# A change to a kernel

A Trainium2 kernel in raw Bass. Each change is traced through the code before it is run; then its result is given, and at the end why.

## The inputs

The reference program's inputs, by name, type and shape:

~~~text
x: float32 [8, 512, 512]
ctx_1024: float32 [8, 120, 512]
g_xattn: float32 [1]
g_ffn: float32 [1]
L0_xattn_Wq: float32 [512, 512]
L0_xattn_bq: float32 [512]
L0_xattn_Wk: float32 [512, 512]
L0_xattn_bk: float32 [512]
L0_xattn_Wv: float32 [512, 512]
L0_xattn_bv: float32 [512]
L0_xattn_We: float32 [8, 512, 512]
L0_xattn_be: float32 [8, 512]
L0_xattn_Wo: float32 [512, 512]
L0_xattn_bo: float32 [512]
L0_ffn_w_gate: float32 [512, 8]
L0_ffn_w_expert: float32 [512, 512]
L0_ffn_b_expert: float32 [512]
~~~

## The kernel

This version passes the check below. Parts that the changes do not touch are left out, as marked.

~~~python
from contextlib import ExitStack
import concourse.bass as bass
from concourse import mybir
F32 = mybir.dt.float32
F32R = mybir.dt.float32r
F16 = mybir.dt.float16
BF16 = mybir.dt.bfloat16
U32 = mybir.dt.uint32
ALU = mybir.AluOpType
ACT = mybir.ActivationFunctionType
AX = mybir.AxisListType
P = 128
B, S, D = 8, 512, 512
SK = 120
H, DK = 16, 32
NE = 8
CAP = 100
NT = S // P
NK = D // P
# ... lines 20 to 25 left out
FFN_SCALE = 64.0
# ... lines 27 to 29 left out
NX = 4
# ... lines 31 to 35 left out
def build(nc, x, ctx, g_xattn, g_ffn, Wq, bq, Wk, bk, Wv, bv, We, be, Wo, bo, w_gate, w_expert, b_expert, out):
# ... lines 37 to 41 left out
    with ExitStack() as st:
        def sb(name, shape, dt):
            return st.enter_context(nc.sbuf_tensor(name, shape, dt))
        def sem(name):
            return st.enter_context(nc.semaphore(name))
        xb = sb("xb", [P, NX, NT, D], F32)
        wqT_hi = sb("wqT_hi", [P, NK, D], F16)
        wqT_lo = sb("wqT_lo", [P, NK, D], F16)
# ... lines 50 to 56 left out
        ident = sb("ident", [P, P], F32)
# ... lines 58 to 68 left out
        route_hi = sb("route_hi", [P, 2, NK, DK], F16)
        route_lo = sb("route_lo", [P, 2, NK, DK], F16)
# ... lines 71 to 76 left out
        bias_unit = sb("bias_unit", [P, 3 * NK], F32)
        gates = sb("gates", [P, 2], F32)
        tanh_g = sb("tanh_g", [P, 2], F32)
        mix_scale = sb("mix_scale", [P, 1], F32)
        neg_half = sb("neg_half", [P, NT], F32)
        ones_col = sb("ones_col", [P, 1], F32)
        place_iota = sb("place_iota", [P, CAP], F32)
# ... lines 84 to 94 stand in the diff
        veps = sb("veps", [P, 3, NT], F32)
        rstd = sb("rstd", [P, 4, NT], F32)
        with ExitStack() as pro:
            def pb(name, shape, dt):
                return pro.enter_context(nc.sbuf_tensor(name, shape, dt))
            raw = [pb(f"raw{i}", [P, NK, D], F32) for i in range(3)]
            w_sum = pb("w_sum", [P, NK, D], F32)
            woT = pb("woT", [P, NK, D], F32)
            be_sb = pb("be_sb", [NE, D], F32)
            bo_bc = pb("bo_bc", [P, D], F32)
# ... lines 105 to 107 left out
        rows = sb("rows", [CAP, NE, D], F32)
        attn_hi = sb("attn_hi", [P, NK, S], F16)
        attn_lo = sb("attn_lo", [P, NK, S], F16)
# ... lines 111 to 113 left out
        with ExitStack() as pro:
            ctx_raw = pb("ctx_raw", [SK, B, D], F32)
            ctxT_hi = pb("ctxT_hi", [P, NK, B * SK], F16)
# ... lines 117 to 124 left out
        q_lo = sb("q_lo", [P, NK, S], F16)
        q_stack = sb("q_stack", [P, HJ, NK, S], F16)
        neg_max = sb("neg_max", [P, NT, NK, HJ], F32)
        shift = sb("shift", [H, S], F16)
# ... lines 129 to 140 left out
        place_hot = sb("place_hot", [P, NT, CAP], F32)
        token = sb("token", [P, NT], F32)
        entry = sb("entry", [P, NT, NW, NE], F32)
        row_n = xb[0:CAP, (B - 3) % NX, :, :]
        last_coef = sb("last_coef", [P, NT], F32)
        far = sb("far", [CAP, NE], F32)
# ... lines 147 to 152 stand in the diff
        pair_b = (g1_b, g0_b)
        s_const = sem("s_const")
        s_bqk = sem("s_bqk")
        s_gates = sem("s_gates")
        s_set = sem("s_set")
        s_setv = sem("s_setv")
# ... lines 159 to 162 left out
        s_pt = sem("s_pt")
        s_pa = sem("s_pa")
        s_pv = sem("s_pv")
        s_ws = sem("s_ws")
        s_kst = sem("s_kst")
        s_x = [sem(f"s_xload{i}") for i in range(NX)]
# ... lines 169 to 206 left out
        s_x2n = sem("s_x2n")
# ... lines 208 to 227 left out
        s_en = sem("s_en")
        s_tb = sem("s_tb")
        s_tab = sem("s_tab")
# ... lines 231 to 238 stand in the diff
        s_ga = [sem(f"s_ga{e}") for e in range(NE)]
        s_txn = sem("s_txn")
        s_tt = sem("s_tt")
# ... lines 242 to 246 left out
        s_x2h = sem("s_x2h")
        s_x2l = sem("s_x2l")
        s_lm = sem("s_lm")
# ... lines 250 to 256 stand in the diff
            n_dve = sum(u["dve"] is not None for u in units) + (dve is not None)
            done = ([(s_pa, n_act)] if act else []) + ([(s_pv, n_dve)] if dve else [])
            i = len(units)
            if late:
                bank = (4, 5, 5, 4, 7)[i - late[0]]
                before = next(u["done"] for u in reversed(units) if u["bank_no"] == bank)
            else:
                bank, before = i % 8, units[i - 8]["done"] if i >= 8 else []
            units.append(dict(pe=pe, needs=list(needs), free=before, bank=ps[:, bank, :], bank_no=bank,
                              act=act, dve=dve, done=done))
            made[name] = done
        def needs_of(*names):
            return [w for n in names for w in made[n]]
# ... lines 270 to 273 left out
        def pair_evac(hi, lo, view, scale):
            return dict(act=lambda e, b: e.activation(hi, view(b), ACT.Copy, scale=scale),
                        dve=lambda e, b: e.scalar_tensor_tensor(out=lo, in0=view(b), scalar=scale,
                                                                in1=hi, op0=ALU.mult, op1=ALU.subtract))
        def turn(src_of, n, cols, rows):
# ... lines 279 to 307 left out
        def products3(e, out_, a, b):
            steps = [(k, pa, pb_) for k in range(NK) for pa, pb_ in ((0, 0), (0, 1), (1, 0))]
# ... lines 310 to 374 left out
        def mix_units():
            def row(e, b):
# ... lines 377 to 465 left out
        def _(e):
            def load(dst, src, s):
                e.dma_start(dst, src).then_inc(s, 16)
            def w_view(w):
                return w.rearrange("(t p) d -> p t d", p=P)
            def load_tiles(n, w):
                for i in range(NK):
                    load(slots[slot_of[n]][:, i, :], w[i * P:(i + 1) * P, :], s_wt[n][i])
            load(bias_rows[0:NK, :], bq.rearrange("(t p) -> t p", p=P), s_bqk)
            load(bias_rows[NK:2 * NK, :], bk.rearrange("(t p) -> t p", p=P), s_bqk)
            load(bias_rows[2 * NK:3 * NK, :], bo.rearrange("(t p) -> t p", p=P), s_bqk)
            load_tiles("wkT", Wk)
            for b_ in range(B):
                load(ctx_raw[:, b_, :], ctx[b_], s_ctx[b_])
            load(gates[:, 0:1], g_xattn.partition_broadcast(P), s_gates)
            load(gates[:, 1:2], g_ffn.partition_broadcast(P), s_gates)
            load_tiles("wvT", Wv)
            load_tiles("wqT", Wq)
# ... lines 484 to 491 stand in the diff
            load(xb[:, 0, :, :], x_rows[0], s_x[0])
            for ex in range(NE):
# ... lines 494 to 502 left out
                load(slots[slot], w_view(We[ex]), s_raw[slot])
                if ex == 2:
                    load(xb[:, 1, :, :], x_rows[1], s_x[1])
            e.wait_ge(s_ws, 5)
            load(xb[:, 2, :, :], x_rows[2], s_x[2])
            first_units_over(e)
            for r in range(-1, B):
                if ok(r + 1):
                    slot = (r + 1) % 2
                    e.wait_ge(s_sc, 4 * max(0, r))
                    load(k_stack[0:3 * DK, slot, :, :], k_scratch[r + 1], s_ks[slot])
# ... lines 514 to 542 left out
        def _(e):
            def mm(out_, a, b, start=True, stop=True, **kw):
                return e.matmul(out_, a, b, start=start, stop=stop, **kw)
            def prepare(_, i):
# ... lines 547 to 549 left out
                u["pe"](e, u["bank"]).then_inc(s_pt, 1)
            for i in range(N_FIRST):
                prepare(0, i)
            e.wait_ge(s_set, SET)
            def parts3(bank, a_hi, a_lo, b_hi, b_lo, hi_wait=None, lo_wait=None, steps_of=slice(None)):
                steps = [(a_hi(k), b(k), hi_wait, k) for k in range(NK) for b in (b_hi, b_lo)]
                steps += [(a_lo(k), b_hi(k), lo_wait, k) for k in range(NK)]
                for i, (a, b, wait, k) in list(enumerate(steps))[steps_of]:
# ... lines 558 to 561 left out
            def x_turn(b, t):
# ... lines 563 to 565 left out
                if t in (0, 2):
                    if ok(b - 2):
                        e.wait_ge(s_x1, 4 * (b - 2) + 3 + t // 2)
                    elif ok(b - 1):
                        e.wait_ge(s_qhi, 4 * b)
                        e.wait_ge(s_qlo, 4 * b)
                        for s_, n in made[("mix", NK - 1)]:
# ... lines 573 to 576 left out
                for k in range(NK):
                    ins = e.transpose(x_bank(t)[:, k * P:(k + 1) * P], xn[:, t, k * P:(k + 1) * P], ident[:, :])
                ins.then_inc(s_xt, 1)
            def scores(b, g):
                if g == 0:
                    e.wait_ge(s_setv, SETV)
                    e.wait_ge(s_set, SET + 2)
# ... lines 584 to 588 left out
                else:
                    e.wait_ge(s_ex, 4 * b + g)
                for j in range(HJ):
# ... lines 592 to 598 stand in the diff
                        prologue_over(e)
                    e.wait_ge(s_lraw, b)
                    e.wait_ge(s_sh, b + 1)
                for j in range(HJ):
                    row = slice(j * DK, (j + 1) * DK)
# ... lines 604 to 609 stand in the diff
                    row = slice(j * DK, (j + 1) * DK)
# ... lines 611 to 616 stand in the diff
                    e.wait_ge(s_xhi, 4 * 1 + 3)
                    e.wait_ge(s_xlo, 4 * 1 + 3)
                    for s_, n in made["wog"]:
                        e.wait_ge(s_, n)
                    for k in range(NK):
                        for o in range(NK):
                            ins = mm(g0_b[:, k * NE:(k + 1) * NE], w_sum[:, o, k * P:(k + 1) * P],
                                     wog[:, o, NE:2 * NE], start=(o == 0), stop=(o == NK - 1))
                    ins.then_inc(s_mg, 1)
            def x2_turn(b, t):
                e.wait_ge(s_x2n, t + 1)
                tail_bank_free(e, "x2", t)
                for k in range(NK):
                    ins = e.transpose(tail_bank("x2", t)[:, k * P:(k + 1) * P], xn[:, t, k * P:(k + 1) * P],
                                      ident[:, :])
                ins.then_inc(s_x2t, 1)
            def route3(bank, part, hi, lo):
                for i, (w, a) in enumerate(((route_hi, hi), (route_lo, hi), (route_hi, lo))):
                    for k in range(NK):
                        ins = mm(bank[k * DK:(k + 1) * DK, :], w[:, part, k, :], a[:, k, :], start=(i == 0), stop=(i == 2))
# ... lines 637 to 675 left out
            def max_scores(b, g):
# ... lines 677 to 681 left out
                for t in range(NT):
                    for j in range(HJ):
                        row = slice(j * DK, (j + 1) * DK)
                        ins = mm(quad[:, j, t * SK:(t + 1) * SK], q_hi[row, g, t * P:(t + 1) * P], k_hi[row, b, g, :])
                ins.then_inc(s_ms, 1)
            def spread_rden(b, g):
                bank = (den_b, num_b)[g % 2]
# ... lines 689 to 696 left out
                mm(bank, head_sel[:, g, :], rden_both[:, :]).then_inc(s_bc, 1)
# ... lines 698 to 726 left out
            def places(b, _):
# ... lines 728 to 734 left out
                bank = places_bank(b)[:, 0:NT * NE]
# ... lines 736 to 738 left out
            def table_rows(b, _):
# ... lines 740 to 753 left out
            run([-1], [
# ... lines 755 to 757 left out
                late_unit(4), (x_turn, 2, 0), (scores, 1, 0),
            ])
            run(range(0, B - 1), [
                (x_turn, 1, 1), (x_turn, 1, 2), (scores, 0, 1), (values, 0, 0), (x_turn, 1, 3),
                (scores, 0, 2), (values, 0, 1), (gate_mix, 0, 0), (scores, 0, 3), (route_x, 1, 0), (q_tile, 1, 0),
                (values, 0, 2), (max_scores, 1, 0), (values, 0, 3),
                (q_tile, 1, 1), (table_rows, -2, 0), (q_tile, 1, 2), (max_scores, 1, 1),
                (spread_rden, 0, 0), (spread_rden, 0, 1), (q_begin, 1, 3), (spread_rden, 0, 2), (spread_rden, 0, 3),
                (q_end, 1, 3),
                (mix_high, 0, 0), (max_scores, 1, 2), (mix_low, 0, 0), (places, -1, 0), (mix_high, 0, 1),
                (max_scores, 1, 3), (mix_low, 0, 1), (route_attn, 0, 0), (mix_high, 0, 2), (max_turn, 1, 0),
                (mix_low, 0, 2), (logits, 0, 0), (mix_high, 0, 3), (x_turn, 2, 0), (scores, 1, 0), (mix_low, 0, 3),
            ])
            def row_turn(_, x_):
                e.wait_ge(s_txn, x_ + 1)
                tail_bank_free(e, "row", x_)
                for k in range(NK):
                    ins = e.transpose(tail_bank("row", x_)[:, k * P:k * P + CAP], row_n[:, x_ % 4, k * P:(k + 1) * P],
# ... lines 776 to 792 stand in the diff
                if x_ >= 4:
                    e.wait_ge(s_to, x_ - 3)
                tok = slice((x_ % 4) * P, (x_ % 4 + 1) * P)
                expert3(quad[:, x_ % 4, :], lambda k: xnT_hi[:, k, tok], lambda k: xnT_lo[:, k, tok]).then_inc(s_tmm, 1)
            def last_product(_, t):
                e.wait_ge(s_x2h, t + 1)
                e.wait_ge(s_x2l, t + 1)
                e.wait_ge(s_to, t + 5)
# ... lines 801 to 808 stand in the diff
                (mix_high, 0, 2), (mix_low, 0, 2), (logits, 0, 0), (mix_high, 0, 3), (mix_low, 0, 3),
                (row_product, 0, 2), (row_turn, 0, 4), (x2_turn, 0, 0), (row_product, 0, 3), (row_turn, 0, 5),
                (x2_turn, 0, 1), (row_product, 0, 4), (x2_turn, 0, 2), (row_turn, 0, 6), (row_product, 0, 5),
                (x2_turn, 0, 3), (row_turn, 0, 7), (row_product, 0, 6), (places, 0, 0), (row_product, 0, 7),
# ... lines 813 to 815 left out
        def _(e):
# ... lines 817 to 827 left out
            def prepare(_, i):
                u = units[i]
                if u["act"] is not None:
                    e.wait_ge(s_pt, i + 1)
                    u["act"](e, u["bank"]).then_inc(s_pa, 1)
# ... lines 833 to 838 left out
            act(tanh_g[:, :], gates[:, :], ACT.Tanh).then_inc(s_tanh, 1)
            e.wait_ge(s_tanh, 1)
            act(mix_scale[:, :], tanh_g[:, 0:1], scale=MIX_SCALE / NE).then_inc(s_tanh, 1)
# ... lines 842 to 861 left out
            def exp(b, g):
# ... lines 863 to 879 left out
            def value_out(b, g):
# ... lines 881 to 888 left out
            def gate_exp(b, _):
                e.wait_ge(s_lsub, b + 1)
                act(l_exp[:, :, :], l_sub[:, :, :], ACT.Exp).then_inc(s_lexp, 1)
            def expert_high(b, _):
                if b == B - 1:
                    e.wait_ge(s_we, 16)
                    e.wait_ge(s_q, 4 * B)
                    act(wqT_hi[:, :, :], xb[:, B % NX, :, :], scale=FFN_SCALE).then_inc(s_wehi, 1)
            def gate_mix_high(b, _):
                if b == 0:
                    e.wait_ge(s_mg, 1)
                    act(route_hi[:, 1, :, NE:2 * NE], g0_b[:, 0:NK * NE].rearrange("p (k e) -> p k e", k=NK),
# ... lines 901 to 907 stand in the diff
                    bias=row_shift[:, x_:x_ + 1]).then_inc(s_txn, 1)
            def row_high(_, x_):
# ... lines 910 to 915 left out
                act(xnT_hi[:, :, (x_ % 4) * P:(x_ % 4) * P + CAP],
                    tail_bank("row", x_).rearrange("p (k s) -> p k s", k=NK)[:, :, 0:CAP]).then_inc(s_thi, 1)
# ... lines 918 to 924 left out
            run([-1], [
                (x_hi, 1, 0), (x_hi, 1, 1), (x_hi, 1, 2), (x_hi, 1, 3), late_unit(1), (q_high, 1, 0),
                (route_x_out, 1, 0), (q_high, 1, 1), (q_high, 1, 2), (q_high, 1, 3), (stack_q, 1, 0), (stack_q, 1, 1),
                late_unit(2), late_unit(3), (shift_row, 1, 0), late_unit(4), (x_hi, 2, 0), (exp, 1, 0),
            ])
            run(range(0, B - 1), [
                (x_hi, 1, 1), (x_hi, 1, 2), (exp, 0, 1), (value_out, 0, 0), (x_hi, 1, 3),
                (exp, 0, 2), (value_out, 0, 1), (gate_mix_high, 0, 0), (exp, 0, 3), (route_x_out, 1, 0), (q_high, 1, 0),
                (value_out, 0, 2), (value_out, 0, 3), (gate_exp, -1, 0),
                (q_high, 1, 1), (rden_high, 0, 0), (q_high, 1, 2), (attn_high, 0, 0), (attn_high, 0, 1),
                (attn_high, 0, 2), (attn_high, 0, 3), (q_high, 1, 3),
# ... lines 936 to 942 stand in the diff
                (row_high, 0, 2), (row_norm, 0, 3), (row_high, 0, 3), (row_norm, 0, 4), (row_norm, 0, 5),
                (row_norm, 0, 6), (row_norm, 0, 7), (gate_exp, 0, 0),
# ... lines 945 to 948 left out
        def _(e):
            e.memset(wgc[:, :, :], 0.0).then_inc(s_setv, 1)
            e.memset(den_sel[:, :, :], 0.0).then_inc(s_setv, 1)
            e.wait_ge(s_setv, 2)
            for g in range(NK):
                e.memset(den_sel[:, g, g::NK], 1.0 / ATTN_SCALE).then_inc(s_setv, 1)
            e.wait_ge(s_set, 2)
            for g in range(NK):
                e.tensor_tensor(head_sel[:, g, :].rearrange("p (j d) -> p j d", d=DK),
                                ident[:, g::DK].unsqueeze(2).to_broadcast([P, HJ, DK]),
                                ident[:, NK + g::DK].unsqueeze(2).to_broadcast([P, HJ, DK]),
                                ALU.add).then_inc(s_setv, 1)
            e.tensor_reduce(low_row[:, :], ident[:, :].rearrange("p (m o g) -> p o m g", o=2, g=NK)[:, 1, :, :],
                            AX.XY, ALU.add).then_inc(s_setv, 1)
            e.wait_ge(s_setv, 11)
            e.tensor_scalar(hi_sign[:, :], low_row[:, :], 2.0, -1.0, ALU.mult, ALU.add).then_inc(s_setv, 1)
            e.tensor_reduce(gate_sum[:, :], ident[:, :].rearrange("p (k c) -> p c k", k=NK)[:, 0:2 * NE, :],
                            AX.X, ALU.add).then_inc(s_setv, 1)
            e.wait_ge(s_setv, 13)
            for half, unit_of in enumerate((1.0 / GATE_SCALE, 1.0 / (ATTN_SCALE * MIX_SCALE))):
                cols = slice(half * NE, (half + 1) * NE)
                e.tensor_scalar(gate_sum[:, cols], gate_sum[:, cols], unit_of, None, ALU.mult).then_inc(s_setv, 1)
            for part in (route_hi, route_lo):
                e.memset(part[:, :, :, :], 0.0).then_inc(s_setv, 1)
            e.memset(cb_col[:, :], 0.0).then_inc(s_setv, 1)
# ... lines 974 to 984 stand in the diff
                    e.wait_ge(s_mv1, 4 * b)
                e.bn_stats(bn_raw[:, 0, t, :], xb[:, b % NX, t, :]).then_inc(s_bn1, 1)
# ... lines 987 to 990 left out
            def prepare(_, i):
                u = units[i]
                if u["dve"] is not None:
                    e.wait_ge(s_pt, i + 1)
                    if u["act"] is not None:
                        e.wait_ge(*u["done"][0])
                    u["dve"](e, u["bank"]).then_inc(s_pv, 1)
            def normalise1(b, t):
# ... lines 999 to 1001 left out
                    e.wait_ge(s_xt, 4 * (b - 1) + t + 1)
                e.tensor_scalar(xn[:, t, :], xb[:, b % NX, t, :], mv[:, b % 2, t, 0:1], rstd[:, b % 2, t:t + 1],
# ... lines 1004 to 1019 stand in the diff
                                    ALU.mult).then_inc(s_route, 1)
                    e.wait_ge(s_route, 1)
                    e.scalar_tensor_tensor(out=route_lo[:, 0, :, 0:NE], in0=wgc[:, :, NE:2 * NE], scalar=GATE_SCALE,
                                           in1=route_hi[:, 0, :, 0:NE], op0=ALU.mult,
                                           op1=ALU.subtract).then_inc(s_route, 1)
                if units[i]["done"] == made[("v", 1)]:
# ... lines 1026 to 1028 left out
                if units[i]["done"] == made[("v", 5)]:
                    e.wait_ge(s_pt, CTX_TURNED)
                    for t in range(NT):
                        normalise1(0, t)
            first_units_over(e)
            def scale_bias(_, __):
                e.wait_ge(s_tanh, 2)
                e.wait_ge(*made["mix_bias"][0])
                e.wait_ge(*made["cb"][0])
                e.tensor_scalar(mix_bias[:, :], mix_bias[:, :], tanh_g[:, 0:1], None, ALU.mult).then_inc(s_setv, 1)
                e.tensor_scalar(cb_col[0:2 * NE, :], cb_col[0:2 * NE, :], tanh_g[0:2 * NE, 0:1], ATTN_SCALE * MIX_SCALE,
                                ALU.mult, ALU.mult).then_inc(s_setv, 1)
            def x_lo(b, t):
                e.wait_ge(s_xhi, 4 * b + t + 1)
                tok = slice(t * P, (t + 1) * P)
                e.tensor_tensor(xnT_lo[:, :, tok], x_bank(t).rearrange("p (k s) -> p k s", k=NK),
                                xnT_hi[:, :, tok], ALU.subtract).then_inc(s_xlo, 1)
# ... lines 1046 to 1050 left out
            def rden_low(b, _):
                e.wait_ge(s_rhi, b + 1)
                e.wait_ge(s_rec, b + 1)
                e.scalar_tensor_tensor(out=rden_both[:, :], in0=rden[:, :], scalar=low_row[:, 0:1],
                                       in1=rden_hi[:, :].bitcast(F32), op0=ALU.mult, op1=ALU.subtract).then_inc(s_rlo, 1)
            def divide(b, g):
                e.wait_ge(s_bc, 4 * b + g + 1)
                e.tensor_tensor(attn[:, g, :], (den_b, num_b)[g % 2], attn[:, g, :], ALU.mult).then_inc(s_at, 1)
            def x1_tile(b, t):
                e.wait_ge(s_mix, 4 * b + t + 1)
                e.wait_ge(s_xbias, b + 1)
                row = xb[:, b % NX, t, :]
                e.scalar_tensor_tensor(out=row, in0=pair_b[t % 2], scalar=1.0 / (ATTN_SCALE * MIX_SCALE), in1=row,
                                       op0=ALU.mult, op1=ALU.add).then_inc(s_x1, 1)
            def stats2(b, t):
                e.wait_ge(s_x1, 4 * b + t + 1)
                e.wait_ge(s_mv2, 4 * b)
                e.bn_stats(bn_raw[:, 1, t, :], xb[:, b % NX, t, :]).then_inc(s_bn2, 1)
# ... lines 1069 to 1074 left out
            def moment2(b, t):
                e.wait_ge(s_bn2, 4 * b + t + 1)
                e.bn_aggr(mv[:, 2 + b % 2, t, :], bn_raw[:, 1, t, :]).then_inc(s_mv2, 1)
            def normalise2(b, t):
# ... lines 1079 to 1081 left out
                e.tensor_scalar(xn[:, t, :], xb[:, b % NX, t, :], mv[:, 2 + b % 2, t, 0:1],
                                rstd[:, 2 + b % 2, t:t + 1], ALU.subtract, ALU.mult).then_inc(s_x2n, 1)
            def q_low(b, g):
                e.wait_ge(s_qhi, 4 * b + g + 1)
                e.scalar_tensor_tensor(out=q_lo[:, g, :], in0=pair_b[g % 2], scalar=bias_cols[:, g:g + 1],
                                       in1=q_hi[:, g, :], op0=ALU.add, op1=ALU.subtract).then_inc(s_qlo, 1)
# ... lines 1088 to 1092 left out
            steps = [0]
            def link(ins):
                steps[0] += 1
                ins.then_inc(s_g, 1)
                e.wait_ge(s_g, steps[0])
            def wide(a):
                return a.unsqueeze(2).to_broadcast([P, NT, NE])
            def route_sum(b, _):
                e.wait_ge(s_setv, SETV)
# ... lines 1102 to 1104 left out
                e.scalar_tensor_tensor(out=partT[:, :], in0=num_b, scalar=cb_col[:, 0:1], in1=part_x[:, b % 2, :],
                                       op0=ALU.add, op1=ALU.add).then_inc(s_pte, 1)
            def logit_sum(b, _):
# ... lines 1108 to 1111 left out
                e.tensor_tensor(l_raw[:, :, :], l_raw[:, :, :], lg[:, :, 1, :], ALU.add).then_inc(s_lraw, 1)
            def logit_gap(b, _):
# ... lines 1114 to 1117 left out
                e.tensor_tensor(l_sub[:, :, :], l_dif[:, :, :], wide(rstd[:, 2 + b % 2, :]), ALU.mult).then_inc(s_lsub, 1)
            def choose(b, _):
                e.wait_ge(s_lsub, b + 1)
                flat = "p t e -> p (t e)"
                link(e.scalar_tensor_tensor(out=ranked[:, :, :].rearrange(flat), in0=l_sub[:, :, :].rearrange(flat),
                                            scalar=0.0, in1=rank8[:, :, :].rearrange(flat),
                                            op0=ALU.is_equal, op1=ALU.mult))
                link(e.tensor_reduce(top_rank[:, :], ranked[:, :, :], AX.X, ALU.max))
                link(e.tensor_tensor(choice[:, :, :], ranked[:, :, :], wide(top_rank[:, :]), ALU.is_equal))
                for t in range(NT):
                    nxt = base_cnt[:, b % 2, t + 1, :] if t + 1 < NT else base_cnt[:, (b + 1) % 2, 0, :]
                    ins = e.tensor_tensor(nxt, base_cnt[:, b % 2, t, :], choice[:, t, :], ALU.add)
# ... lines 1130 to 1133 left out
            def gate_value(b, _):
                e.wait_ge(s_lexp, b + 1)
                e.wait_ge(s_en, b)
                link(e.tensor_reduce(l_sum[:, :], l_exp[:, :, :], AX.X, ALU.add))
                e.reciprocal(gate[:, :], l_sum[:, :]).then_inc(s_gt, 1)
            def gate_mix_low(b, _):
                if b == 0:
                    e.wait_ge(s_mgh, 1)
                    e.scalar_tensor_tensor(out=route_lo[:, 1, :, NE:2 * NE],
# ... lines 1143 to 1152 stand in the diff
                pl = places_bank(b)[:, 0:NT * NE].rearrange("p (t e) -> p t e", e=NE)
                e.tensor_tensor(place_all[:, :, :], pl, choice[:, :, :], ALU.mult).then_inc(s_plr, 1)
                e.wait_ge(s_plr, b + 1)
                link(e.tensor_reduce(place[:, :], place_all[:, :, :], AX.X, ALU.add))
            def enter(b, _):
# ... lines 1158 to 1161 left out
                link(e.tensor_scalar(token[:, :], token_iota[:, :], float(b * S), None, ALU.add))
                e.tensor_tensor(entry[:, :, 0, :], choice[:, :, :], wide(token[:, :]), ALU.mult)
                e.tensor_tensor(entry[:, :, 2, :], choice[:, :, :], wide(mv[:, 2 + b % 2, :, 0]), ALU.mult)
                e.tensor_tensor(entry[:, :, 3, :], choice[:, :, :], wide(rstd[:, 2 + b % 2, :]), ALU.mult)
                e.tensor_tensor(entry[:, :, 1, :], choice[:, :, :], wide(gate[:, :]), ALU.mult).then_inc(s_en, 1)
            def add_table(b, _):
# ... lines 1168 to 1170 left out
                tab = table[:, :, :].rearrange(flat)
                e.tensor_tensor(tab, table_bank(b)[0:CAP, 0:NW * NE], tab, ALU.add).then_inc(s_tab, 1)
            late_unit = lambda i: (prepare, 1, N_FIRST + i)
            run([-1], [
# ... lines 1175 to 1177 left out
                (stats1, 2, 2), (stats1, 2, 3), (moments1, 2, 0), late_unit(3), (normalise1, 2, 0), late_unit(4),
                (normalise1, 2, 1), (normalise1, 2, 2), (x_lo, 2, 0), (normalise1, 2, 3),
            ])
            run(range(0, B - 1), [
                (x_lo, 1, 1), (x_lo, 1, 2), (stats2, -1, 2), (stats2, -1, 3), (moments2, -1, 0), (enter, -2, 0),
                (x_lo, 1, 3), (gate_mix_low, 0, 0), (stats1, 2, 0), (stats1, 2, 1), (stats1, 2, 2), (stats1, 2, 3),
                (moments1, 2, 0), (logit_gap, -1, 0), (choose, -1, 0), (q_low, 1, 0), (maxima, 1, 0),
                (reciprocal, 0, 0), (q_low, 1, 1), (add_table, -2, 0), (rden_low, 0, 0),
                (divide, 0, 0), (divide, 0, 1), (q_low, 1, 2), (divide, 0, 2), (divide, 0, 3), (maxima, 1, 1),
                (q_low, 1, 3),
# ... lines 1188 to 1204 stand in the diff
                    e.wait_ge(s_tmm, x_ - 3)
                tok = slice((x_ % 4) * P, (x_ % 4) * P + CAP)
# ... lines 1207 to 1216 stand in the diff
                e.wait_ge(s_ahi, 4 * b + g + 1)
                e.wait_ge(s_mix, 4 * b)
                e.wait_ge(s_pat, b)
                e.tensor_tensor(attn_lo[:, g, :], attn[:, g, :], attn_hi[:, g, :],
                                ALU.subtract).then_inc(s_alo, 1)
            def x2_lo(_, t):
                e.wait_ge(s_x2h, t + 1)
                tok = slice(t * P, (t + 1) * P)
                e.tensor_tensor(q_lo[:, :, tok], tail_bank("x2", t).rearrange("p (k s) -> p k s", k=NK),
                                q_hi[:, :, tok], ALU.subtract).then_inc(s_x2l, 1)
            def last_coefs(b, _):
                e.wait_ge(s_gt, b + 1)
# ... lines 1229 to 1258 stand in the diff
            n = [0]
            def made_const(ins):
                n[0] += 1
                ins.then_inc(s_set, 1)
            made_const(e.memset(ident[:, :], 0.0))
            e.wait_ge(s_set, 1)
            made_const(e.affine_select(out=ident[:, :], in_=ident[:, :], compare_op=ALU.not_equal, fill=1.0,
# ... lines 1266 to 1273 left out
            made_const(e.iota(place_iota[:, :], pattern=[[1, CAP]], base=1, channel_multiplier=0,
# ... lines 1275 to 1283 left out
            def rsqrt(done_mv, s_ve, s_rs, mean_var, tmp, dst, half_c):
                e.tensor_scalar(tmp, mean_var, EPS, None, ALU.add).then_inc(s_ve, 1)
# ... lines 1286 to 1308 left out
            def sum_we(ex):
# ... lines 1310 to 1316 left out
                e.tensor_tensor(w_sum[:, :, :], first, slots[slot_of[f"we{ex}"]], ALU.add).then_inc(s_ws, 1)
# ... lines 1318 to 1326 left out
            def attn_low(b, g):
# ... lines 1328 to 1330 left out
                e.tensor_tensor(attn_lo[:, g, :], attn[:, g, :], attn_hi[:, g, :],
                                ALU.subtract).then_inc(s_alo, 1)
            def add_bias(b, _):
                e.wait_ge(s_setv, SETV)
                e.wait_ge(s_xn, 4 * b + 4)
                for t in range(NT):
                    row = xb[:, b % NX, t, :]
                    ins = e.tensor_tensor(row, row, mix_bias[:, :], ALU.add)
                ins.then_inc(s_xbias, 1)
            def clear_rows(b, _):
                prologue_over(e)
                e.wait_ge(s_mg, 1)
                e.memset(rows[:, :, :], 0.0).then_inc(s_clr, 1)
# ... lines 1344 to 1352 left out
            e.wait_ge(s_row, 1)
# ... lines 1354 to 1388 left out
~~~

## The check

Each version is built for the chip and then run in the instruction-level simulator with its race detector on. The run must end, and the outputs must be finite and agree with the reference within bounds. A version can fail by a data race, a semaphore race, a deadlock, NaN or inf, wrong values, a read of memory that it has not written, or a refusal by the build. The simulator fills memory that was never written with NaN and refuses most reads of bytes that still belong to an earlier tile. The race detector takes semaphore waits and drains, with what follows from them, as order. Queue order serves between TensorE's matmuls and transposes, except in the row-tile case below; on another engine it does not order a compute instruction's write after an earlier compute instruction's read, whatever the distance. It also counts as data races, when nothing orders them, two engines on one PSUM bank and 32-partition quadrant, reads included; two matmuls from different row tiles of one tiling mode into one bank and quadrant; and two Pool instructions in which different Q7 cores both read or both write the same 16 partitions, the cores being counted from each operand's start partition. A wait on an engine's compute instruction covers its earlier compute instructions. Most reads of SBUF or PSUM bytes last written under another tensor's name are refused, padding included.

## Change 1, to the kernel above

~~~diff
--- before.py
+++ after.py
@@ -84,11 +84,7 @@
         token_iota = sb("token_iota", [P, NT], F32)
         rank8 = sb("rank8", [P, NT, NE], F32)
         table = sb("table", [CAP, NW, NE], F32)
-        b_raw = sb("b_raw", [2, D], F32)
-        b_sign = sb("b_sign", [2, 1], F32)
-        b_hi = sb("b_hi", [2, D], F16)
-        b_both = sb("b_both", [P, D], F16)
-        two_rows = sb("two_rows", [P, P], F16)
+        b_bc = sb("b_bc", [P, D], F32)
         base_cnt = sb("base_cnt", [P, 2, NT, NE], BF16)
         bn_raw = sb("bn_raw", [P, 2, NT, 6], F32)
         mv = sb("mv", [P, 4, NT, 2], F32)
@@ -147,6 +143,8 @@
         row_ix = sb("row_ix", [CAP, NE], U32)
         coef = sb("coef", [CAP, NE], F32)
         row_shift = sb("row_shift", [CAP, NE], F32)
+        bias_coef = sb("bias_coef", [CAP, NE], F32)
+        last_gate = sb("last_gate", [P, NT], F32)
         ps = st.enter_context(nc.psum_tensor("ps", [P, 8, 512], F32))
         quad = ps[:, 0:4, :]
         num_b, den_b, g0_b, g1_b = (ps[:, i, :] for i in range(4, 8))
@@ -231,8 +229,8 @@
         s_row = sem("s_row")
         s_clr = sem("s_clr")
         s_bex = sem("s_bex")
-        s_both = sem("s_both")
-        s_two = sem("s_two")
+        s_rb = sem("s_rb")
+        s_lb = sem("s_lb")
         s_we = sem("s_we")
         s_wehi = sem("s_wehi")
         s_welo = sem("s_welo")
@@ -250,7 +248,7 @@
         s_lc = sem("s_lc")
         s_lo = sem("s_lo")
         s_ls = sem("s_ls")
-        SET, SETV, N_CONST = 13, 25, 3 + NK
+        SET, SETV, N_CONST = 13, 23, 3 + NK
         units, made, late = [], {}, []
         def unit(name, pe, needs=(), act=None, dve=None):
             n_act = sum(u["act"] is not None for u in units) + (act is not None)
@@ -484,8 +482,7 @@
             load(bv_bc[:, :], bv.partition_broadcast(SK), s_const)
             load(bo_bc[:, :], bo.partition_broadcast(P), s_const)
             load(be_sb[:, :], be, s_const)
-            for i in range(2):
-                load(b_raw[i:i + 1, :], b_expert.rearrange("(o d) -> o d", o=1), s_bex)
+            load(b_bc[:, :], b_expert.partition_broadcast(P), s_bex)
             for k in range(NK):
                 load(wg[:, k, :], w_gate[k * P:(k + 1) * P, :], s_const)
             load_tiles("woT", Wo)
@@ -592,7 +589,7 @@
                     ins = mm(quad[0:SK, j, :], k_stack[0:STACK, b % 2, j, g * SK:(g + 1) * SK],
                              q_stack[0:STACK, j, g, :])
                 ins.then_inc(s_sc, 1)
-            def values(b, g):
+            def weight_sums(b, g):
                 e.wait_ge(s_ex, 4 * b + g + 1)
                 if g == 0:
                     if b == 0:
@@ -604,6 +601,7 @@
                     ins = mm(den_b[row, :], den_sel[:, g, :], probs[:, g % 2, j, :], start=(g == 0), stop=(g == NK - 1))
                 if g == NK - 1:
                     ins.then_inc(s_den, 1)
+            def value_sums(b, g):
                 if g:
                     e.wait_ge(s_num, 4 * b + g)
                 for j in range(HJ):
@@ -611,6 +609,9 @@
                     col = g * P + j * DK
                     ins = mm(num_b[row, :], v_all[:, b, col:col + DK], probs[:, g % 2, j, :])
                 ins.then_inc(s_val, 1)
+            def values(b, g):
+                weight_sums(b, g)
+                value_sums(b, g)
             def gate_mix(b, _):
                 if b == 0:
                     e.wait_ge(s_ws, NE - 1)
@@ -776,17 +777,15 @@
                                       ident[0:CAP, 0:CAP])
                 ins.then_inc(s_tt, 1)
             def expert3(bank, hi, lo):
-                mm(bank, two_rows[:, :], b_both[:, :], stop=False)
                 steps = [(hi(k), b(k)) for k in range(NK) for b in (lambda k: wqT_hi[:, k, :], lambda k: wqT_lo[:, k, :])]
                 steps += [(lo(k), wqT_hi[:, k, :]) for k in range(NK)]
                 for i, (a, b) in enumerate(steps):
-                    ins = mm(bank, a, b, start=False, stop=(i == len(steps) - 1))
+                    ins = mm(bank, a, b, start=(i == 0), stop=(i == len(steps) - 1))
                 return ins
             def row_product(_, x_):
                 if x_ == 0:
                     e.wait_ge(s_wehi, 1)
                     e.wait_ge(s_welo, 1)
-                    e.wait_ge(s_both, 1)
                     e.wait_ge(s_ex, 4 * B)
                 e.wait_ge(s_thi, x_ + 1)
                 e.wait_ge(s_tlo, x_ + 1)
@@ -801,8 +800,8 @@
                 tok = slice(t * P, (t + 1) * P)
                 expert3(quad[:, t, :], lambda k: q_hi[:, k, tok], lambda k: q_lo[:, k, tok]).then_inc(s_lm, 1)
             run([B - 1], [
-                (scores, 0, 1), (values, 0, 0), (scores, 0, 2), (values, 0, 1), (table_rows, -2, 0), (places, -1, 0),
-                (scores, 0, 3), (values, 0, 2), (table_rows, -1, 0), (values, 0, 3),
+                (scores, 0, 1), (values, 0, 0), (scores, 0, 2), (table_rows, -2, 0), (values, 0, 1), (places, -1, 0),
+                (scores, 0, 3), (weight_sums, 0, 2), (table_rows, -1, 0), (value_sums, 0, 2), (values, 0, 3),
                 (row_turn, 0, 0), (spread_rden, 0, 0), (spread_rden, 0, 1), (row_turn, 0, 1), (row_product, 0, 0),
                 (spread_rden, 0, 2), (spread_rden, 0, 3), (row_turn, 0, 2), (row_product, 0, 1), (row_turn, 0, 3),
                 (mix_high, 0, 0), (mix_low, 0, 0), (mix_high, 0, 1), (mix_low, 0, 1), (route_attn, 0, 0),
@@ -901,7 +900,7 @@
                         scale=mix_scale[:, 0:1]).then_inc(s_mgh, 1)
             def row_norm(_, x_):
                 e.wait_ge(s_ga[x_], 16)
-                e.wait_ge(s_row, 4)
+                e.wait_ge(s_row, 2)
                 if x_ >= 4:
                     e.wait_ge(s_tt, x_ - 3)
                 act(row_n[:, x_ % 4, :], rows[:, x_, :], ACT.Identity, scale=table[:, 3, x_:x_ + 1],
@@ -936,7 +935,7 @@
                 (stack_q, 1, 0), (stack_q, 1, 1), (expert_high, 1, 0), (shift_row, 1, 0), (x_hi, 2, 0), (exp, 1, 0),
             ])
             run([B - 1], [
-                (exp, 0, 1), (value_out, 0, 0), (exp, 0, 2), (gate_exp, -1, 0), (value_out, 0, 1),
+                (exp, 0, 1), (value_out, 0, 0), (gate_exp, -1, 0), (exp, 0, 2), (value_out, 0, 1),
                 (exp, 0, 3), (value_out, 0, 2), (value_out, 0, 3),
                 (row_norm, 0, 0), (rden_high, 0, 0), (row_high, 0, 0), (row_norm, 0, 1), (attn_high, 0, 0),
                 (attn_high, 0, 1), (row_high, 0, 1), (row_norm, 0, 2), (attn_high, 0, 2), (attn_high, 0, 3),
@@ -974,11 +973,7 @@
             e.memset(wog[:, :, :], 0.0).then_inc(s_setv, 1)
             e.memset(bias_unit[:, 0:2 * NK], QK_SCALE).then_inc(s_setv, 1)
             e.memset(bias_unit[:, 2 * NK:3 * NK], 1.0).then_inc(s_setv, 1)
-            e.tensor_copy(two_rows[:, :], ident[:, 0:1].to_broadcast([P, P])).then_inc(s_setv, 1)
-            e.memset(b_both[:, :], 0.0).then_inc(s_setv, 1)
             e.wait_ge(s_setv, SETV - 2)
-            e.tensor_tensor(two_rows[:, :], two_rows[:, :], ident[:, 1:2].to_broadcast([P, P]),
-                            ALU.add).then_inc(s_two, 1)
             def stats1(b, t):
                 e.wait_ge(s_x[b % NX], 16 * (b // NX + 1))
                 if b:
@@ -1004,16 +999,6 @@
                                 ALU.subtract, ALU.mult).then_inc(s_xn, 1)
             for i in range(N_FIRST):
                 prepare(0, i)
-                if units[i]["done"] == made[("v", 0)]:
-                    e.wait_ge(s_bex, 16 * 2)
-                    e.tensor_scalar(b_sign[:, :], ident[0:2, 1:2], 2.0 * FFN_SCALE, -FFN_SCALE, ALU.mult,
-                                    ALU.add).then_inc(s_two, 1)
-                    e.wait_ge(s_two, 2)
-                    e.tensor_scalar(b_hi[:, :], b_raw[:, :], b_sign[:, 0:1], None, ALU.mult).then_inc(s_two, 1)
-                    e.tensor_scalar(b_raw[:, :], b_raw[:, :], ident[0:2, 1:2], FFN_SCALE, ALU.mult,
-                                    ALU.mult).then_inc(s_two, 1)
-                    e.wait_ge(s_two, 4)
-                    e.tensor_tensor(b_both[0:2, :], b_raw[:, :], b_hi[:, :], ALU.subtract).then_inc(s_both, 1)
                 if units[i]["done"] == made["wg_mean"]:
                     e.wait_ge(*made["wg_mean"][0])
                     e.tensor_scalar(route_hi[:, 0, :, 0:NE], wgc[:, :, NE:2 * NE], GATE_SCALE, None,
@@ -1143,10 +1128,11 @@
                                            in0=g0_b[:, 0:NK * NE].rearrange("p (k e) -> p k e", k=NK),
                                            scalar=mix_scale[:, 0:1], in1=route_hi[:, 1, :, NE:2 * NE],
                                            op0=ALU.mult, op1=ALU.subtract).then_inc(s_mgl, 1)
-            def expert_low(_, __):
-                e.wait_ge(s_wehi, 1)
-                e.scalar_tensor_tensor(out=wqT_lo[:, :, :], in0=xb[:, B % NX, :, :], scalar=FFN_SCALE,
-                                       in1=wqT_hi[:, :, :], op0=ALU.mult, op1=ALU.subtract).then_inc(s_welo, 1)
+            def expert_low(b, _):
+                if b == B - 1:
+                    e.wait_ge(s_wehi, 1)
+                    e.scalar_tensor_tensor(out=wqT_lo[:, :, :], in0=xb[:, B % NX, :, :], scalar=FFN_SCALE,
+                                           in1=wqT_hi[:, :, :], op0=ALU.mult, op1=ALU.subtract).then_inc(s_welo, 1)
             def read_places(b, _):
                 e.wait_ge(s_pl, b + 1)
                 e.wait_ge(s_ch, b + 1)
@@ -1188,17 +1174,18 @@
                 (maxima, 1, 2), (x1_tile, 0, 0), (read_places, -1, 0), (maxima, 1, 3), (x1_tile, 0, 1),
                 (route_sum, 0, 0), (stats2, 0, 0), (stats2, 0, 1), (x1_tile, 0, 2), (normalise1, 2, 0),
                 (logit_sum, 0, 0), (normalise1, 2, 1), (normalise1, 2, 2), (x_lo, 2, 0), (gate_value, -1, 0),
-                (x1_tile, 0, 3), (normalise1, 2, 3),
+                (expert_low, 1, 0), (x1_tile, 0, 3), (normalise1, 2, 3),
             ])
             def row_index(_, __):
                 e.wait_ge(s_tab, B - 1)
                 link(e.tensor_scalar(far[:, :], table[:, 0, :], 0.0, FAR, ALU.is_equal, ALU.mult))
                 e.scalar_tensor_tensor(out=row_ix[:, :], in0=far[:, :], scalar=-1.0, in1=table[:, 0, :],
                                        op0=ALU.add, op1=ALU.add).then_inc(s_row, 1)
+                e.scalar_tensor_tensor(out=row_shift[:, :], in0=table[:, 2, :], scalar=-1.0, in1=table[:, 3, :],
+                                       op0=ALU.mult, op1=ALU.mult).then_inc(s_row, 1)
                 e.tensor_scalar(coef[:, :], table[:, 1, :], tanh_g[0:CAP, 1:2], 1.0 / FFN_SCALE,
                                 ALU.mult, ALU.mult).then_inc(s_row, 1)
-                e.scalar_tensor_tensor(out=row_shift[:, :], in0=table[:, 2, :], scalar=-1.0, in1=table[:, 3, :],
-                                       op0=ALU.mult, op1=ALU.mult).then_inc(s_row, 2)
+                e.tensor_scalar(bias_coef[:, :], table[:, 1, :], tanh_g[0:CAP, 1:2], None, ALU.mult).then_inc(s_row, 1)
             def row_lo(_, x_):
                 e.wait_ge(s_thi, x_ + 1)
                 if x_ >= 4:
@@ -1207,10 +1194,15 @@
                 bank = tail_bank("row", x_).rearrange("p (k s) -> p k s", k=NK)[:, :, 0:CAP]
                 e.tensor_tensor(xnT_lo[:, :, tok], bank, xnT_hi[:, :, tok],
                                 ALU.subtract).then_inc(s_tlo, 1)
+            def row_bias(_, x_):
+                e.wait_ge(s_bex, 16)
+                e.wait_ge(s_txn, x_ + 1)
+                e.wait_ge(s_row, 4)
+                e.scalar_tensor_tensor(out=rows[:, x_, :], in0=b_bc[0:CAP, :], scalar=bias_coef[:, x_:x_ + 1],
+                                       in1=rows[:, x_, :], op0=ALU.mult, op1=ALU.add).then_inc(s_rb, 1)
             def row_out(_, x_):
                 e.wait_ge(s_tmm, x_ + 1)
-                e.wait_ge(s_txn, x_ + 1)
-                e.wait_ge(s_row, 2)
+                e.wait_ge(s_rb, x_ + 1)
                 e.scalar_tensor_tensor(out=rows[:, x_, :], in0=quad[0:CAP, x_ % 4, :], scalar=coef[:, x_:x_ + 1],
                                        in1=rows[:, x_, :], op0=ALU.mult, op1=ALU.add).then_inc(s_to, 1)
             def last_attn_low(b, g):
@@ -1229,30 +1221,42 @@
                 e.scalar_tensor_tensor(out=last_coef[:, :], in0=place[:, :], scalar=CAP + 0.5, in1=gate[:, :],
                                        op0=ALU.is_lt, op1=ALU.mult).then_inc(s_lc, 1)
                 e.wait_ge(s_lc, 1)
-                e.tensor_scalar(last_coef[:, :], last_coef[:, :], tanh_g[:, 1:2], 1.0 / FFN_SCALE,
-                                ALU.mult, ALU.mult).then_inc(s_lc, 1)
+                e.tensor_scalar(last_gate[:, :], last_coef[:, :], tanh_g[:, 1:2], None, ALU.mult).then_inc(s_lc, 1)
+                e.wait_ge(s_lc, 2)
+                e.tensor_scalar(last_coef[:, :], last_gate[:, :], 1.0 / FFN_SCALE, None, ALU.mult).then_inc(s_lc, 1)
+            def last_bias(b, t):
+                e.wait_ge(s_bex, 16)
+                e.wait_ge(s_x2n, t + 1)
+                e.wait_ge(s_lc, 2)
+                row = xb[:, b % NX, t, :]
+                e.scalar_tensor_tensor(out=row, in0=b_bc[:, :], scalar=last_gate[:, t:t + 1], in1=row,
+                                       op0=ALU.mult, op1=ALU.add).then_inc(s_lb, 1)
             def last_out(b, t):
                 e.wait_ge(s_lm, t + 1)
-                e.wait_ge(s_x2n, t + 1)
-                e.wait_ge(s_lc, 2)
+                e.wait_ge(s_lb, t + 1)
+                e.wait_ge(s_lc, 3)
                 row = xb[:, b % NX, t, :]
                 e.scalar_tensor_tensor(out=row, in0=quad[:, t, :], scalar=last_coef[:, t:t + 1], in1=row,
                                        op0=ALU.mult, op1=ALU.add).then_inc(s_lo, 1)
             run([B - 1], [
                 (stats2, -1, 2), (stats2, -1, 3), (moments2, -1, 0), (enter, -2, 0), (logit_gap, -1, 0),
                 (choose, -1, 0), (gate_value, -1, 0), (add_table, -2, 0), (read_places, -1, 0),
-                (enter, -1, 0), (expert_low, 0, 0), (add_table, -1, 0), (row_index, 0, 0),
+                (enter, -1, 0), (add_table, -1, 0), (row_index, 0, 0),
                 (reciprocal, 0, 0), (rden_low, 0, 0), (row_lo, 0, 0), (divide, 0, 0), (divide, 0, 1), (row_lo, 0, 1),
-                (last_attn_low, 0, 0), (last_attn_low, 0, 1), (divide, 0, 2), (divide, 0, 3), (row_out, 0, 0),
-                (last_attn_low, 0, 2), (last_attn_low, 0, 3), (row_lo, 0, 2), (row_out, 0, 1), (row_lo, 0, 3),
-                (x1_tile, 0, 0), (stats2, 0, 0), (moment2, 0, 0), (x1_tile, 0, 1), (stats2, 0, 1), (moment2, 0, 1),
-                (route_sum, 0, 0), (x1_tile, 0, 2), (stats2, 0, 2), (moment2, 0, 2), (logit_sum, 0, 0),
+                (last_attn_low, 0, 0), (last_attn_low, 0, 1), (divide, 0, 2), (divide, 0, 3), (row_bias, 0, 0),
+                (row_out, 0, 0), (last_attn_low, 0, 2), (last_attn_low, 0, 3), (row_lo, 0, 2), (row_bias, 0, 1),
+                (row_out, 0, 1), (row_lo, 0, 3), (row_bias, 0, 2),
+                (x1_tile, 0, 0), (stats2, 0, 0), (moment2, 0, 0), (row_bias, 0, 3),
+                (x1_tile, 0, 1), (stats2, 0, 1), (moment2, 0, 1), (route_sum, 0, 0),
+                (x1_tile, 0, 2), (stats2, 0, 2), (moment2, 0, 2), (logit_sum, 0, 0),
                 (normalise2, 0, 0), (normalise2, 0, 1), (x1_tile, 0, 3), (stats2, 0, 3), (moment2, 0, 3),
-                (row_out, 0, 2), (normalise2, 0, 2), (normalise2, 0, 3), (logit_gap, 0, 0), (choose, 0, 0),
-                (row_lo, 0, 4), (x2_lo, 0, 0), (row_out, 0, 3), (row_lo, 0, 5), (x2_lo, 0, 1),
-                (gate_value, 0, 0), (row_out, 0, 4), (x2_lo, 0, 2), (row_lo, 0, 6), (row_out, 0, 5), (x2_lo, 0, 3),
-                (row_lo, 0, 7), (row_out, 0, 6), (read_places, 0, 0), (last_coefs, 0, 0), (row_out, 0, 7),
-                (last_out, 0, 0), (last_out, 0, 1), (last_out, 0, 2), (last_out, 0, 3),
+                (row_bias, 0, 4), (row_out, 0, 2), (normalise2, 0, 2), (normalise2, 0, 3), (logit_gap, 0, 0),
+                (choose, 0, 0), (row_lo, 0, 4), (x2_lo, 0, 0), (row_out, 0, 3), (row_lo, 0, 5), (x2_lo, 0, 1),
+                (gate_value, 0, 0), (row_bias, 0, 5), (row_out, 0, 4), (x2_lo, 0, 2), (row_lo, 0, 6), (row_bias, 0, 6),
+                (row_out, 0, 5), (x2_lo, 0, 3), (row_lo, 0, 7), (row_bias, 0, 7), (row_out, 0, 6),
+                (read_places, 0, 0), (last_coefs, 0, 0), (last_bias, 0, 0), (row_out, 0, 7), (last_bias, 0, 1),
+                (last_out, 0, 0), (last_bias, 0, 2), (last_out, 0, 1), (last_bias, 0, 3), (last_out, 0, 2),
+                (last_out, 0, 3),
             ])
         @block.gpsimd
         def _(e):
~~~

### Trace

1. Hunks in order.
 - Buffers: `b_raw`, `b_sign`, `b_hi`, `b_both`, `two_rows` go; `b_bc` [128,512] F32, `bias_coef` [100,8] and `last_gate` [128,4] come.
 - Semaphores: `s_both`, `s_two` go; `s_rb`, `s_lb` come. `SETV` changes from 25 to 23.
 - Load: one broadcast on `s_bex` replaces two row loads.
 - PE: `values` is split into `weight_sums` and `value_sums`; `expert3` loses its bias matmul; `row_product` loses its `s_both` wait; the tail order moves `table_rows`.
 - ACT: `row_norm` waits for `s_row` 2; `gate_exp(-1)` moves one place up in the tail.
 - DVE: the two_rows and b_both work goes; `expert_low` moves into the main loop; `row_index` is reordered; `row_bias` and `last_bias` are added; `last_coefs` grows; the tail list is re-laid.

2. Does `SETV` still match? Increments before the wait: 2 memsets, 4 `den_sel`, 4 `head_sel`, `low_row` (11), `hi_sign` (12), `gate_sum` (13), two scalings (15), `route_hi/lo` (17), `cb_col` (18), `wog` (19), two `bias_unit` (21). `SETV - 2` is 21. `scale_bias` adds two, giving 23. The internal waits 2, 11 and 13 precede the removed increments, so none shifts.

3. Space: 2048+4+1024+1024+256 = 4356 bytes per partition go and 2048+32+16 = 2096 come, before padding. The total falls. The semaphore count is unchanged.

4. `b_bc` is written on all 128 partitions by `b_expert.partition_broadcast(P)`, the same form as `bo` uses two lines above, with b_expert one-dimensional in the old rearrange. It has one DMA and one increment of 16. Both readers wait `e.wait_ge(s_bex, 16)`, and the Trainium skill's DMA page says the full 16 means that all data has landed. `N_CONST` counts only `s_const` loads (bv, bo, be, four wg = 7) and stays right.

5. Removed waits: the DVE's `s_bex` 32 and its `s_two` waits guarded only the deleted tensors. The PE's `s_both` guarded `b_both`. In `expert3` the first of 12 matmuls now has `start=(i == 0)`, which clears and overwrites its bank; each x_ or t has its own quad bank, so no other group's bits are lost. Old product: FFN_SCALE*b plus the scaled product, times gate*tanh/FFN_SCALE. New: b*gate*tanh added separately. The values agree.

6. `row_index`: `s_row` goes row_ix 1, row_shift 2, coef 3, bias_coef 4. `row_norm` needs row_shift and waits for 2; the gather side waits for 1. `row_out` dropped its `s_row` wait; is `coef` covered? `row_bias` waits for `s_row` 4 earlier on the same queue, and `row_out` waits for `s_rb`, so coef is complete. Empty slots have gate 0 in the table, hence zero bias.

7. `row_bias(x_)` overwrites `rows[:, x_]`, which ACT reads in `row_norm(x_)`. Its wait `s_txn, x_ + 1` closes that read and, through `s_ga[x_]`, the gather's write. Then `row_out` waits `s_rb, x_ + 1`, so the same-engine read-after-write has the semaphore that the Trainium skill's VectorE page asks for. All operands start at partition 0; `row_out` has only one PSUM input.

8. Could the new `row_bias` places stall the DVE for ever? x_=0 and 1 follow `row_lo` 0 and 1, which already need their `row_norm`. x_=2 and 3 follow `row_lo(3)`, likewise. x_=4 stands before `row_out(2)`: ACT's `row_norm(4)` follows `row_high(3)` and needs `s_tt` 1, both already reached. Gather 4 is issued on unprinted Pool lines; printed dependencies ask only for row_ix and the clear. x_=5 to 7 stand after `gate_value(7)`, whose `gate_exp` follows `row_norm(7)` on ACT.

9. `last_coefs`: mask times gate (1), `last_gate` (2), then `last_coef` is overwritten after a wait for 2, so the read of last_coef is finished. `last_bias(t)` waits for `s_lc` 2 and `s_x2n, t + 1`, which protects the row from `normalise2`. `last_out` waits for `s_lb, t + 1` and `s_lc` 3. Order t=0: bias, row_out(7), bias 1, out 0; the last is out 3 after bias 3.

10. `expert_low` at r=6 has b=7, so it runs once; r=0 to 5 give b=1 to 6 and skip. It waits for `s_wehi` 1, and `expert_high` waits for `s_q` 32, so all batch 7 readers of wqT_lo are done before it is overwritten. Can it block? ACT reaches `expert_high` after `stack_q`, whose inputs come from `q_high(7,*)` earlier on ACT; the `q_low(7,*)` stand earlier on the DVE. The PE's q work precedes the mixes, so it does not need x1_tile(6,3). `s_we` comes from a load whose lines are left out; it reuses slot 0, batch 4's, whose stats2 and x1 are finished by the start of r=5. A dependence of that load on x1_tile(6,3) would make a cycle, but nothing printed shows one.

11. Tail PE order: scores 1, values 0, scores 2, table_rows(5), values 1, places(6), scores 3, weights 2, table_rows(6), value 2, values 3. Which banks may the table use? `table_bank` is unprinted. In the passing order values(2) followed it with only `s_num` before writing num_b, with no wait on `s_tab`; den_b held an open group. That rules out both in the tail and points to a mix bank. `s_en` 6, if waited for as entry requires, comes after DVE's x1_tile(6,3), freeing those banks. The lost implied wait `s_num` 29 concerns num_b only.

12. Cycle check on `gate_exp(6)` before exp(7,2): it waits for `s_lsub` 7. DVE reaches logit_gap(6) after stats2, moments2 and enter(5), none printed as needing exp(7,2). Then choose, gate_value(6), add_table(5) after table_rows(5); read_places(6) after places(6); enter(6) frees table_rows(6); value_sums(2) then needs value_out(1), issued before exp(3). It advances.

13. Splitting `values` keeps `s_den` on the last weight matmul and `s_val` on the last value matmul. probs slot 0 is read by value_sums(2) with no later exp to overwrite it; in the main loop the wrapper issues the same sequence.

14. No fault follows from the printed lines. The riskiest new access is `row_bias` rewriting `rows` under ACT's read, closed by `e.wait_ge(s_txn, x_ + 1)`; the remaining doubt is the unprinted w_expert load against the earlier `expert_low`. The forecast is a pass.

Verdict before the run: it passes the check (chance of passing: 85 in 100).

### Result

The version passed the check. It also gave the right result on a Trainium2 chip.

## Why change 1 passed

A near version failed with a data race:

~~~text
RaceCondition: Single-core race (core 0)
READ(bias_unit) without proper synchronization with prior op WRITE(bias_unit) which is DVE instruction #20, but this READ is only synchronized with DVE instructions through #13.
Prior Instruction I-5385 : DVE Memset out=[dt.float32@bias_unit_set:[[12, 128], [1, 8]]] mode=Const constant=1098907648  update:S[s_setv]++1
Current Instruction I-5388 : DVE TensorTensor wait:S[s_pt]>=1 out=[dt.float32@bias_cols_set:[[12, 128], [1, 12]]] in=[dt.float32@ps_set:[[4096, 128], [1, 12]], dt.float32@bias_unit_set:[[12, 128], [1, 12]]] op=AluOpType.mult  update:S[s_pv]++1
~~~

From that version to this one:

~~~diff
--- before.py
+++ after.py
@@ -974,4 +974,5 @@
             e.memset(bias_unit[:, 0:2 * NK], QK_SCALE).then_inc(s_setv, 1)
             e.memset(bias_unit[:, 2 * NK:3 * NK], 1.0).then_inc(s_setv, 1)
+            e.wait_ge(s_setv, SETV - 2)
             def stats1(b, t):
                 e.wait_ge(s_x[b % NX], 16 * (b // NX + 1))
~~~

The easiest place to break was the DVE's start. With `two_rows` gone, `e.wait_ge(s_setv, SETV - 2)` loses the instruction that stood directly under it and looks spare. It also orders the two `bias_unit` memsets before the first unit's DVE read of them.

The printed increments before the wait number 21, the two memsets being the 20th and 21st. `SETV` at 23 makes the wait 21, so it covers both. In the kernel before the change the same line waited for 23, two more increments being counted there.

The near version differs only by lacking this line. Its message fits: the memset with eight columns is "DVE instruction #20", and the reader, a TensorTensor waiting on `S[s_pt]>=1`, is synchronised "only ... through #13", the earlier `e.wait_ge(s_setv, 13)`. The `s_pt` wait tells of the PE, not of the DVE's own memsets. The second memset is likely exposed too; the message does not name it.

The deciding rule comes from the message, and from the check's text, which takes semaphore waits and drains as order. The Trainium skill's VectorE page agrees that a same-engine read-after-write needs a semaphore, though it measured one intervening DVE op as removing stale reads. The near version on a chip: not run.

The trace in hindsight. The forecast was right. Step 2 decided it: its count of 21 and the total of 23 hold. But it checked only that the number matches and never said that the kept wait covers `bias_unit`, so the main risk closed unnamed.

Step 5 is false in "each x_ or t has its own quad bank": `quad[:, x_ % 4, :]` and `quad[:, t, :]` share four banks among them, and the `s_to` waits in `row_product` and `last_product` keep the groups apart.

Step 10 is false in "whose stats2 and x1 are finished by the start of r=5": `(stats2, -1, 2)` and `(stats2, -1, 3)` for batch 4 run inside the r=5 list. Its x1 tiles and its stats2 of tiles 0 and 1 are issued before.

Step 11's bank choice is a guess from left-out lines, as are the load in step 10 and the gather in step 8. The pass settles for the simulated run that none of these deadlocks or races.

To carry over. When a change deletes the instruction under a wait and renumbers the semaphore, list every earlier write the wait covers and find the later readers, here `bias_unit` on the same engine, besides recounting the increments.
